# A change to a kernel

A Trainium2 kernel in raw Bass. Each change is traced through the code before it is run; then its result is given, and at the end why.

## The reference

~~~python
import numpy as np
import jax
import jax.numpy as jnp
def _softmax(x, axis=-1):
    return jax.nn.softmax(x, axis=axis)
def _gelu(x):
    return jax.nn.gelu(x, approximate=True)
def _silu(x):
    return jax.nn.silu(x)
def _sigmoid(x):
    return jax.nn.sigmoid(x)
def _layernorm(x, axis=-1, eps=1e-05):
    m = jnp.mean(x, axis=axis, keepdims=True)
    v = jnp.var(x, axis=axis, keepdims=True)
    return (x - m) / jnp.sqrt(v + eps)
def _scatter_add(tgt, idx, src, axis=0):
    return tgt.at[idx].add(src)
def _segment_sum(src, seg, n):
    return jax.ops.segment_sum(src, seg, n)
kernel_name = 'mk_seq_postln_d1_jaxref_r4_0c1eed'
def setup_inputs(seed: int=0):
    np.random.seed(seed)
    _w = jnp.asarray
    def _L0_attn_setup():
        import jax, jax.numpy as jnp
        import numpy as np
        B, T, D = (8, 1024, 256)
        LN_EPS = 1e-05
        def _diagonal_ssm_layer(x, Wd, bd, Wi, bi, gamma, beta):
            decays = jax.nn.sigmoid(jnp.einsum('btd,de->bte', x, Wd) + bd)
            inj = jnp.einsum('btd,de->bte', x, Wi) + bi
            def step(h, di):
                d, i = di
                h = d * h + i
                return (h, h)
            h0 = jnp.zeros((x.shape[0], x.shape[2]), dtype=x.dtype)
            _, states = jax.lax.scan(step, h0, (decays.transpose(1, 0, 2), inj.transpose(1, 0, 2)))
            states = states.transpose(1, 0, 2)
            mean = jnp.mean(states, axis=-1, keepdims=True)
            var = jnp.var(states, axis=-1, keepdims=True)
            normed = (states - mean) * jax.lax.rsqrt(var + LN_EPS) * gamma + beta
            return normed + x
        key = jax.random.key(seed)
        k0, k1, k2 = jax.random.split(key, 3)
        scale = 0.02
        x = jax.random.normal(k0, (B, T, D), dtype=jnp.float32)
        Wd = jax.random.normal(k1, (D, D), dtype=jnp.float32) * scale
        bd = jnp.full((D,), 1.4, dtype=jnp.float32)
        Wi = jax.random.normal(k2, (D, D), dtype=jnp.float32) * scale
        bi = jnp.zeros((D,), dtype=jnp.float32)
        gamma = jnp.ones((D,), dtype=jnp.float32)
        beta = jnp.zeros((D,), dtype=jnp.float32)
        return {'x': x, 'Wd': Wd, 'bd': bd, 'Wi': Wi, 'bi': bi, 'gamma': gamma, 'beta': beta}
    _L0_attn_in = _L0_attn_setup()
    def _L0_ffn_setup():
        import jax, jax.numpy as jnp
        import numpy as np
        E, K = (8, 4)
        B, S, D = (4, 256, 256)
        H = D * 2 * 4 // 3
        def _swiglu(u, w1, w2, w3):
            h = jnp.einsum('...d,hd->...h', u, w1)
            v = jnp.einsum('...d,hd->...h', u, w2)
            return jnp.einsum('...h,dh->...d', jax.nn.sigmoid(h) * h * v, w3)
        key = jax.random.key(seed)
        ks = jax.random.split(key, 9)
        std = 0.02
        return {'x': jax.random.normal(ks[0], (B, S, D), jnp.float32), 'Wg': jax.random.normal(ks[1], (E, D), jnp.float32) * std, 'routing_bias': jnp.zeros((E,), jnp.float32), 'W1': jax.random.normal(ks[2], (E, H, D), jnp.float32) * std, 'W2': jax.random.normal(ks[3], (E, H, D), jnp.float32) * std, 'W3': jax.random.normal(ks[4], (E, D, H), jnp.float32) * std, 'Ws1': jax.random.normal(ks[5], (H, D), jnp.float32) * std, 'Ws2': jax.random.normal(ks[6], (H, D), jnp.float32) * std, 'Ws3': jax.random.normal(ks[7], (D, H), jnp.float32) * std}
    _L0_ffn_in = _L0_ffn_setup()
    _d = {'L0_attn_x': _L0_attn_in['x'], 'L0_attn_Wd': _L0_attn_in['Wd'], 'L0_attn_bd': _L0_attn_in['bd'], 'L0_attn_Wi': _L0_attn_in['Wi'], 'L0_attn_bi': _L0_attn_in['bi'], 'L0_attn_gamma': _L0_attn_in['gamma'], 'L0_attn_beta': _L0_attn_in['beta'], 'L0_ffn_Wg': _L0_ffn_in['Wg'], 'L0_ffn_routing_bias': _L0_ffn_in['routing_bias'], 'L0_ffn_W1': _L0_ffn_in['W1'], 'L0_ffn_W2': _L0_ffn_in['W2'], 'L0_ffn_W3': _L0_ffn_in['W3'], 'L0_ffn_Ws1': _L0_ffn_in['Ws1'], 'L0_ffn_Ws2': _L0_ffn_in['Ws2'], 'L0_ffn_Ws3': _L0_ffn_in['Ws3']}
    _x0 = _d['L0_attn_x']
    _d['L0_attn_x'] = jax.random.normal(jax.random.fold_in(jax.random.key(seed), 1), (2, 2048, 256), dtype=_x0.dtype)
    del _x0
    return _d
def reference(L0_attn_x, L0_attn_Wd, L0_attn_bd, L0_attn_Wi, L0_attn_bi, L0_attn_gamma, L0_attn_beta, L0_ffn_Wg, L0_ffn_routing_bias, L0_ffn_W1, L0_ffn_W2, L0_ffn_W3, L0_ffn_Ws1, L0_ffn_Ws2, L0_ffn_Ws3):
    def _L0_attn_ref(x, Wd, bd, Wi, bi, gamma, beta):
        import jax, jax.numpy as jnp
        import numpy as np
        B, T, D = (8, 1024, 256)
        LN_EPS = 1e-05
        def _diagonal_ssm_layer(x, Wd, bd, Wi, bi, gamma, beta):
            decays = jax.nn.sigmoid(jnp.einsum('btd,de->bte', x, Wd) + bd)
            inj = jnp.einsum('btd,de->bte', x, Wi) + bi
            def step(h, di):
                d, i = di
                h = d * h + i
                return (h, h)
            h0 = jnp.zeros((x.shape[0], x.shape[2]), dtype=x.dtype)
            _, states = jax.lax.scan(step, h0, (decays.transpose(1, 0, 2), inj.transpose(1, 0, 2)))
            states = states.transpose(1, 0, 2)
            mean = jnp.mean(states, axis=-1, keepdims=True)
            var = jnp.var(states, axis=-1, keepdims=True)
            normed = (states - mean) * jax.lax.rsqrt(var + LN_EPS) * gamma + beta
            return normed + x
        return _diagonal_ssm_layer(x, Wd, bd, Wi, bi, gamma, beta)
    def _L0_ffn_ref(x, Wg, routing_bias, W1, W2, W3, Ws1, Ws2, Ws3):
        import jax, jax.numpy as jnp
        import numpy as np
        E, K = (8, 4)
        B, S, D = (4, 256, 256)
        H = D * 2 * 4 // 3
        def _swiglu(u, w1, w2, w3):
            h = jnp.einsum('...d,hd->...h', u, w1)
            v = jnp.einsum('...d,hd->...h', u, w2)
            return jnp.einsum('...h,dh->...d', jax.nn.sigmoid(h) * h * v, w3)
        gate = jnp.einsum('bsd,ed->bse', x, Wg) + routing_bias
        _, top_idx = jax.lax.top_k(gate, K)
        mask = jax.nn.one_hot(top_idx, E, dtype=gate.dtype).sum(-2)
        masked_gate = jnp.where(mask > 0, gate, -jnp.inf)
        probs = jax.nn.softmax(masked_gate, axis=-1)
        weights = probs * mask
        out = _swiglu(x, Ws1, Ws2, Ws3)
        h1 = jnp.einsum('bsd,ehd->ebsh', x, W1)
        h2 = jnp.einsum('bsd,ehd->ebsh', x, W2)
        eo = jnp.einsum('ebsh,edh->ebsd', jax.nn.sigmoid(h1) * h1 * h2, W3)
        out = out + jnp.einsum('ebsd,bse->bsd', eo, weights)
        return out
    x = L0_attn_x
    x = _layernorm(x + _L0_attn_ref(x, L0_attn_Wd, L0_attn_bd, L0_attn_Wi, L0_attn_bi, L0_attn_gamma, L0_attn_beta), axis=-1)
    x = _layernorm(x + _L0_ffn_ref(x, L0_ffn_Wg, L0_ffn_routing_bias, L0_ffn_W1, L0_ffn_W2, L0_ffn_W3, L0_ffn_Ws1, L0_ffn_Ws2, L0_ffn_Ws3), axis=-1)
    return x
_drawn_inputs = setup_inputs
def setup_inputs(seed=0):
    import zlib
    import numpy as np
    out = dict(_drawn_inputs(seed))
    spreads = {'L0_attn_bd': (1.399999976158142, 0.2),
     'L0_attn_bi': (0.0, 0.1),
     'L0_attn_gamma': (1.0, 0.2),
     'L0_attn_beta': (0.0, 0.1),
     'L0_ffn_routing_bias': (0.0, 0.8)}
    factors = {'L0_ffn_Wg': 5.618,
     'L0_ffn_W1': 4.065,
     'L0_ffn_W2': 3.999,
     'L0_ffn_W3': 4.004,
     'L0_ffn_Ws1': 3.615,
     'L0_ffn_Ws2': 3.563,
     'L0_ffn_Ws3': 3.561}
    for name, (base, spread) in spreads.items():
        noise = np.random.default_rng([zlib.crc32(name.encode()), seed]).standard_normal(out[name].shape)
        drawn = base * np.exp(spread * noise) if base else spread * noise
        out[name] = jnp.asarray(drawn.astype(out[name].dtype))
    for name, factor in factors.items():
        out[name] = (out[name] * factor).astype(out[name].dtype)
    return out
~~~

## The kernel

This version passes the check below. Parts that the changes do not touch are left out, as marked.

~~~python
from contextlib import ExitStack
import numpy as np
import concourse.bass as bass
from concourse import mybir
P = 128
ALU = mybir.AluOpType
ACT = mybir.ActivationFunctionType
F32 = mybir.dt.float32
F16 = mybir.dt.float16
U32 = mybir.dt.uint32
AX_X = mybir.AxisListType.X
I32 = mybir.dt.int32
LN_EPS = 1e-5
TT = 512
JT = TT // P
TB = 256
JB = TB // P
XS = 16.0
WS = 64.0
# ... lines 20 to 23 left out
class Tally:
    def __init__(self, eng, sem, per_turn=0, turn=0):
        self.eng, self.sem, self.base, self.n = eng, sem, turn * per_turn, 0
    def add(self, ins):
        self.n += 1
        return ins.then_inc(self.sem, 1)
    def wait(self):
        self.eng.wait_ge(self.sem, self.base + self.n)
def build(nc, xT, x_tok, small, wpack, out):
    E1 = wpack.shape[0]
    E = E1 - 1
    K = 4
    N, D = x_tok.shape
    B = 2
    H = 682
    FC, REM, KD = dims(H, D)
    NC = FC + 1
    NT = N // P
# ... lines 42 to 44 left out
    NS = N // TB
    S1 = 9
    S2 = NS - S1
    NR = K * N // TB + E
    MW = KD * (2 * FC + 1) * P
# ... lines 50 to 56 stand in the diff
    BIG = 32768.0
    OG, OB, OR, OC, OGW = 0, D, 2 * D, 2 * D + E, 2 * D + E + 4
    OW = OGW + KD * E
    SM = OW + 2 * KD * D
    NG = K * N // P + E
    assert small.shape[1] == SM and KD == 2 and B == 2 and JB == 2 and NG * P < BIG
    assert HVS == 4 and NC == 6
    assert NT < FIELD and NR < FIELD and (NG + 1) * FIELD ** 2 < 1 << 24
    OWN = [[], [0, 1], [2], [3], [4], [], [5, 6]]
# ... lines 66 to 73 stand in the diff
            return ctx.enter_context(nc.sbuf_tensor(name, shape, dt))
        def sem(name):
            return ctx.enter_context(nc.semaphore(name))
        sm = sb("sm", [P, SM], F32)
# ... lines 78 to 86 stand in the diff
        def jd(n):
            return work[:, n, :].rearrange("p (j d) -> p j d", j=JT)
        xt, dec, inj, st, u, zr, yb = ([v(2 * n + b) for b in range(B)]
# ... lines 90 to 96 stand in the diff
        carry = sb("carry", [P, B, KD], F32)
        stat = sb("stat", [P, 8, 6], F32)
        mv1 = [sb(f"mv1{b}", [P, JT, 2], F32) for b in range(B)]
        mv2 = [sb(f"mv2{b}", [P, JT, 2], F32) for b in range(B)]
        ve = sb("ve", [P, JT], F32)
        rs1 = [sb(f"rs1{b}", [P, JT], F32) for b in range(B)]
        rs2 = [sb(f"rs2{b}", [P, JT], F32) for b in range(B)]
        gate = sb("gate", [P, NT, E], F32)
        top = sb("top", [P, NT, 8], F32)
        topi = sb("topi", [P, NT, 8], U32)
        topf = sb("topf", [P, NT, K], F32)
        ex = sb("ex", [P, NT, E], F32)
        es = sb("es", [P, NT], F32)
        iota_e = sb("iota_e", [P, E], F32)
        iota_r = sb("iota_r", [P, 1], F32)
        mask = sb("mask", [P, NT, E], F32)
        mask_h = sb("mask_h", [P, NT, E], F16)
        seg = sb("seg", [P, E, NT], F32)
# ... lines 115 to 121 stand in the diff
        cnt_i = sb("cnt_i", [P, 3, E], I32)
        pair_n = sb("pair_n", [P, E // 2], F32)
        blocks = sb("blocks", [P, E], I32)
# ... lines 125 to 129 left out
        wshared = sb("wshared", [P, 2 * (MW + DW)], F16)
# ... lines 131 to 133 left out
        wa, w3 = zip(*[weight_set(f) for f in
                       [work[:, w * SETW:(w + 1) * SETW, :].rearrange("p n f -> p (n f)").bitcast(F16)
                        for w in range(2)] + [wshared]])
        SH = 2
        xb = ([sb(f"xb{n}", [P, 2 * KD, TB], F16) for n in range(2)]
              + [sb(f"xb_odd{n}", [P, 2 * KD, TB], F16) for n in range(2)]
              + [sb(f"xb_half{n}", [P, 2 * KD, P], F16) for n in range(2)])
        sil = sb("sil", [P, SLOTS, TB], F32)
        g32 = sb("g32", [P, SLOTS, TB], F32)
# ... lines 143 to 151 stand in the diff
        na = sb("na", [P, 8], F32)
        nb = sb("nb", [P, 8], F32)
        psA = ctx.enter_context(nc.psum_tensor("psA", [P, 4, 512], F32))
        psB = ctx.enter_context(nc.psum_tensor("psB", [P, 2, 512], F32))
        psC = ctx.enter_context(nc.psum_tensor("psC", [P, 2, 512], F32))
# ... lines 157 to 160 left out
        x_loaded = [sem(f"x_loaded{b}") for b in range(B)]
        weights_loaded = sem("weights_loaded")
        bases_written = sem("bases_written")
# ... lines 164 to 170 stand in the diff
        dve_steps = sem("dve_steps")
        states_ready = sem("states_ready")
# ... lines 173 to 193 left out
        mask_ready = sem("mask_ready")
        ranks_ready = sem("ranks_ready")
# ... lines 196 to 202 stand in the diff
        up_weights_ready = sem("up_weights_ready")
        xb_loaded = sem("xb_loaded")
        spare_filled = sem("spare_filled")
# ... lines 206 to 209 left out
        gated_low_ready = sem("gated_low_ready")
        down_ready = sem("down_ready")
# ... lines 212 to 218 stand in the diff
        out_stored = sem("out_stored")
        block = ctx.enter_context(nc.Block())
        gamma = sm[:, OG:OG + D]
        beta = sm[:, OB:OB + D]
        rb = sm[:, OR:OR + E]
        bd = sm[:, OC:OC + 2]
        bi = sm[:, OC + 2:OC + 4]
        wg = sm[:, OGW:OGW + KD * E]
        wdi = sm[:, OW:OW + 2 * KD * D].rearrange("p (w k e) -> p w k e", w=2, k=KD)
        NCONST = 12
        steps = range(NSTEP)
        def tok(s):
            return (s % B) * (N // B) + s // B * TT
        def counted(eng, sem_, value):
# ... lines 233 to 239 stand in the diff
        def expert_row(eng, e):
            word = eng.value_load(blocks[0:1, bass.ds(e, 1)], min_val=1, max_val=(NG + 1) * FIELD ** 2 - 1)
            groups = eng.snap(word & (FIELD - 1), min_val=1, max_val=NT)
            first = eng.snap((word >> FIELD_BITS) & (FIELD - 1), min_val=0, max_val=NR)
            group = eng.snap(word >> (2 * FIELD_BITS), min_val=0, max_val=NG) if eng in moves_rows else None
            return eng.snap(groups >> 1), eng.snap(groups & 1), first, group
        def pair_rows(eng, p):
            if eng in moves_rows:
                return [expert_row(eng, 2 * p + w) for w in range(2)]
            word = eng.value_load(pairs[0:1, bass.ds(p, 1)], min_val=1, max_val=(NT + 1) * FIELD ** 2 - 1)
            first = eng.snap(word & (FIELD - 1), min_val=0, max_val=NR)
            n = [eng.snap((word >> FIELD_BITS) & (FIELD - 1), min_val=1, max_val=NT),
# ... lines 252 to 258 left out
        def expert_blocks(eng, w, row, run):
            full, half, first, group = row
            double = eng.snap(full >> 1)
            odd = eng.snap(full & 1)
            def rows_from(n):
                return None if group is None else group + JB * n
            with eng.If(double > 0):
                with eng.Fori(0, double) as i:
                    for slot in range(2):
                        run(TB, first + (2 * i + slot), rows_from(2 * i + slot), slot)
            with eng.If(odd > 0):
                done = eng.snap(2 * double)
                run(TB, eng.snap(first + done), None if group is None else eng.snap(group + JB * done), 2 + w)
            with eng.If(half > 0):
                run(P, eng.snap(first + full), None if group is None else eng.snap(group + JB * full), 4 + w)
# ... lines 274 to 277 left out
        LOTS = [i for i in range(S2) if FINISH[i]]
        ORDER = []
        for i in range(S2):
            ORDER += [q for q in dict.fromkeys([S1 + i] + FINISH[i]) if q not in ORDER]
        assert sorted(ORDER) == list(range(NS))
        def experts(eng, run, first=None):
            with eng.Fori(0, E // 2) as p:
                pair = pair_rows(eng, p)
                for w in range(2):
                    if first:
                        first(2 * p + w)
                    expert_blocks(eng, w, pair[w], lambda T, b, group, slot: run(w, T, b, group, slot))
        @block.sync
        def _(sp):
            sp.dma_start(sm[:, OW:SM], small[:, OW:SM]).then_inc(wdi_loaded, 16)
# ... lines 293 to 314 stand in the diff
                sp.dma_start(xt[s % B], xT[:, :, tok(s):tok(s) + TT]).then_inc(xT_loaded[s % B], 16)
            def load_residual(s):
                if s >= B:
                    sp.wait_ge(first_normed, s - B + 1)
                sp.dma_start(u[s % B], x_tok[tok(s):tok(s) + TT, :].rearrange("(j p) d -> p j d", p=P))\
                    .then_inc(x_loaded[s % B], 16)
            load_turned(0)
            sp.dma_start(sm[:, 0:OW], small[:, 0:OW]).then_inc(small_loaded, 16)
# ... lines 323 to 335 left out
            sp.wait_ge(y_low_ready, NSTEP)
            for i in range(1, S1):
                load_shared(i, i, early_slot(i))
# ... lines 339 to 350 stand in the diff
                        sp.wait_ge(scattered[e][i], 16 * NT // 2)
                if e < 2:
                    sp.wait_ge(pads_written[e], 16 * (E - 1 if e else 1))
                expert_blocks(sp, e % 2, expert_row(sp, e), load_rows)
            r = blocks_until(sp, E - 1)
            for i in range(S1, NS):
                load_shared(r + i, i, late_slot(i))
        @block.gpsimd
        def _(pool):
# ... lines 360 to 363 left out
            pool.affine_select(out=ident[:, :], in_=ident[:, :], compare_op=ALU.not_equal, fill=1.0, base=0,
                               pattern=[[-1, P]], channel_multiplier=1).then_inc(consts_ready, 1)
            pool.affine_select(out=tri[:, :], in_=tri[:, :], compare_op=ALU.is_gt, fill=0.0, base=0,
                               pattern=[[1, P]], channel_multiplier=-1).then_inc(consts_ready, 1)
            pool.memset(seg[:, :, 0:1], 0.0).then_inc(consts_ready, 1)
            pool.memset(ones[:, :], 1.0).then_inc(consts_ready, 1)
            pool.memset(one8[:, :], 1.0).then_inc(consts_ready, 1)
            pool.memset(zeros[:, :], 0.0).then_inc(consts_ready, 1)
            pool.memset(neg_half[:, :], -0.5).then_inc(consts_ready, 1)
            pool.memset(carry[:, :, :], 0.0).then_inc(consts_ready, 1)
            pool.memset(g_hi[:, :, :], 0.0).then_inc(consts_ready, 1)
            pool.memset(w3[SH][:, 1, FC * D:DW], 0.0).then_inc(consts_ready, 1)
            pool.iota(iota_e[:, :], pattern=[[1, E]], base=0, channel_multiplier=0,
                      allow_small_or_imprecise_dtypes=True).then_inc(consts_ready, 1)
            pool.iota(iota_r[:, :], pattern=[[P, 1]], base=0, channel_multiplier=1,
                      allow_small_or_imprecise_dtypes=True).then_inc(consts_ready, 1)
            pool.sem_inc(down_read, 1)
            pool.sem_inc(gated_ready, HVS)
            pool.sem_inc(gated_low_ready, SLOTS)
            pool.sem_inc(rows_stored, 16)
            pool.wait_ge(small_loaded, 16)
            pool.wait_ge(consts_ready, NCONST)
            t = Tally(pool, pool_steps)
            def rstd(mv, rs, mv_sem, s, rs_sem):
# ... lines 388 to 392 left out
                pool.sem_inc(rs_sem, 1)
# ... lines 394 to 424 left out
            for s in steps:
# ... lines 426 to 436 left out
                if 1 <= s <= len(pieces):
                    low_part(t, SH, *pieces[s - 1])
                    if s == 4:
                        t.wait()
                        pool.sem_inc(up_weights_ready, 1)
                    if s == len(pieces):
                        t.wait()
                        pool.sem_inc(weight_set_ready, 1)
                        fetch(1)
            low_rows(NSTEP - 1)
            def convert(n, w):
# ... lines 448 to 455 left out
                pool.sem_inc(weight_set_ready, 1)
# ... lines 457 to 460 left out
            for w in range(2):
                last = pool.memset(w3[w][:, 1, FC * D:DW], 0.0)
            last.then_inc(consts_ready, 1)
            pool.wait_ge(consts_ready, NCONST + 1)
# ... lines 465 to 470 stand in the diff
                    if n > 1:
# ... lines 472 to 515 stand in the diff
                    counted(pool, down_ready, done + S1)
                    convert(e + 3, e % 2)
                    if e + 4 <= E:
                        fetch(e + 4)
                if e >= E - K:
                    counted(pool, rows_stored, done * 16 + 16)
                    combine(e - (E - K))
        @block.scalar
        def _(act):
# ... lines 525 to 536 left out
            def copies(s, rest=True):
# ... lines 538 to 540 left out
                act.activation(y_hl[:, g0:g0 + JT, 0, :], yb[b], ACT.Copy, scale=XS).then_inc(y_high_ready, 1)
                if s:
                    act.wait_ge(y_low_ready, s)
                act.activation(low_room[:, :, :], yb[b], ACT.Copy, scale=XS).then_inc(y_scaled, 1)
                act.wait_ge(yT_turned, s + 1)
                act.activation(yT, psC[:, :, :], ACT.Copy).then_inc(yT_ready, 1)
                if rest:
                    copy_y(s)
            def copy_y(s):
                g0 = tok(s) // P
                act.activation(y[:, g0:g0 + JT, :], yb[s % B], ACT.Copy).then_inc(y_copied, 1)
            def twice(s):
                act.wait_ge(x_loaded[s % B], 16 * (s // B) + 16)
                act.activation(u[s % B], u[s % B], ACT.Copy, scale=2.0).then_inc(x_doubled, 1)
# ... lines 555 to 565 left out
            def ffn_block(g, T=TB, ahead=None, beside=None):
                def silu(c):
# ... lines 568 to 570 left out
                    r0 = 0 if c < FC else R2
                    act.activation(sil[r0:r0 + n, c % SLOTS, 0:T], psA[0:n, c % HVS, 0:T], ACT.Silu,
                                   scale=1.0 / (XS * WS)).then_inc(silu_ready, 1)
                def high(c):
                    act.wait_ge(gated_ready, NC * g + c + 1 + HVS)
                    n = P if c < FC else REM
                    act.activation(g_hi[0:n, c, 0:T], g32[0:n, c % SLOTS, 0:T], ACT.Copy).then_inc(gated_high_ready, 1)
# ... lines 578 to 582 left out
                for c in range(first, NC):
# ... lines 584 to 587 left out
                        silu(c)
                    else:
                        silu(c)
# ... lines 591 to 602 stand in the diff
                    .then_inc(rows_stored, 16)
            ffn_block(0, ahead=lambda: copies(NSTEP - 1, rest=False))
            copy_y(NSTEP - 1)
            ffn_block(1)
            act.wait_ge(shifted_ready, 1)
            act.activation(ex[:, :, :], ex[:, :, :], ACT.Exp).then_inc(exps_ready, 1)
            act.activation(nmv[:, 0, 0:2], bd, ACT.Silu).then_inc(table_loaded, 1)
            act.wait_ge(table_loaded, 1)
# ... lines 611 to 617 stand in the diff
                if part == 0:
                    act.wait_ge(lot_ready, lot + 1)
                groups = list(enumerate(q * JB + j for q in FINISH[LOTS[lot]] for j in range(JB)))
                for a, n in groups[part * len(groups) // parts:(part + 1) * len(groups) // parts]:
                    act.activation(y[:, n, :], y[:, n, :], ACT.Identity, scale=nr[:, a:a + 1], bias=nb[:, a:a + 1])\
                        .then_inc(groups_normed, 1)
            def store(lot):
                act.wait_ge(groups_normed, JB * sum(len(FINISH[i]) for i in LOTS[:lot + 1]))
                pairs = FINISH[LOTS[lot]]
                for run in [[q for q in pairs if q >= S1], [q for q in pairs if q < S1]]:
                    if run:
                        q, m = run[0], len(run)
                        act.dma_start(out[q * TB:(q + m) * TB, :].rearrange("(j p) d -> p j d", p=P),
                                      y[:, q * JB:(q + m) * JB, :]).then_inc(out_stored, 16)
                        stored[0] += 1
            for i in range(S2):
                lot = LOTS.index(i - 2) if i - 2 in LOTS else None
# ... lines 635 to 642 left out
        def _(pe):
            pe.wait_ge(wdi_loaded, 16)
            def products(s, ms=range(KD)):
                b = s % B
                pe.wait_ge(xT_loaded[b], 16 * (s // B) + 16)
                for m in ms:
                    for w in range(2):
# ... lines 650 to 652 left out
                        for k in range(KD):
                            last = pe.matmul(psA[:, q, :], wdi[:, w, k, m * P:(m + 1) * P], xt[b][:, k, :],
                                             start=(k == 0), stop=(k == KD - 1))
                        last.then_inc(products_ready, 1)
            def states(s):
                b = s % B
                pe.wait_ge(states_ready, 2 * s + 2)
                for h in range(2):
                    if s:
                        pe.wait_ge(states_read, 2 * (s - 1) + h + 1)
                    for j in range(2):
                        for m in range(KD):
                            t0 = (2 * h + j) * P
                            last = pe.transpose(psB[:, h, j * D + m * P:j * D + (m + 1) * P],
                                                st[b][:, m, t0:t0 + P], ident[:, :])
                    last.then_inc(states_turned, 1)
            def y_turned(s):
# ... lines 670 to 673 left out
                for k in range(KD):
                    for j in range(JT):
                        last = pe.transpose(psC[:, k, j * P:(j + 1) * P], yb[b][:, j, k * P:(k + 1) * P], ident[:, :])
                last.then_inc(yT_turned, 1)
            def gates(s):
                pe.wait_ge(yT_ready, s + 1)
                for j in range(JT):
                    for k in range(KD):
                        last = pe.matmul(psC[:, 0, j * E:(j + 1) * E], yT[:, k, j * P:(j + 1) * P],
                                         wg[:, k * E:(k + 1) * E], start=(k == 0), stop=(k == KD - 1))
                last.then_inc(logits_summed, 1)
# ... lines 685 to 689 left out
            def up(w, g, chunks, T=TB, slot=0):
                W = wa[w][:, :, :].rearrange("p s (k c n) -> p s k c n", k=KD, n=P)
                def side(dst, ci):
                    for k in range(KD):
                        for n, (ws, xs_) in enumerate([(0, 0), (0, 1), (1, 0)]):
# ... lines 695 to 701 stand in the diff
                    last = side(psA[:, c % HVS, 0:T], 2 * c)
                    if c < FC:
                        last = side(psA[:, c % HVS, TB:TB + T], 2 * c + 1)
                    last.then_inc(up_ready, 1)
            def down(w, g, T=TB):
                W3 = w3[w][:, :, :].rearrange("p s (c d) -> p s c d", d=D)
                pe.wait_ge(down_read, g + 1)
                for c in range(NC):
                    pe.wait_ge(gated_low_ready, NC * g + c + 1 + SLOTS)
                    for j in range(T // P):
                        o = psB[:, j, 0:D]
# ... lines 713 to 716 left out
                        else:
                            r = R2 + REM
                            for ws in range(2):
                                last = pe.matmul(o, g_hi[0:r, c, j * P:(j + 1) * P], W3[0:r, ws, c, :],
                                                 start=False, stop=(ws == 1))
                last.then_inc(down_ready, 1)
# ... lines 723 to 728 left out
            pe.wait_ge(consts_ready, NCONST)
# ... lines 730 to 768 left out
        def _(dve):
            dve.wait_ge(small_loaded, 16)
            dve.wait_ge(consts_ready, NCONST)
            t = Tally(dve, dve_steps)
            def scan(s, m):
# ... lines 774 to 779 left out
                dve.tensor_tensor_scan(st[b][:, m, :], dec[b][:, m, :], inj[b][:, m, :], carry[:, b, m:m + 1],
                                       ALU.mult, ALU.add).then_inc(states_ready, 1)
# ... lines 782 to 828 left out
            def logits(s):
                g0 = tok(s) // P
                dve.wait_ge(logits_summed, s + 1)
                dve.tensor_tensor(gate[:, g0:g0 + JT, :], psC[:, 0, 0:JT * E].rearrange("p (t e) -> p t e", e=E),
                                  rb.unsqueeze(1).to_broadcast([P, JT, E]), ALU.add).then_inc(logits_ready, 1)
# ... lines 834 to 837 left out
            def largest():
# ... lines 839 to 845 left out
            def choose():
# ... lines 847 to 852 left out
                tek = hot.rearrange("p (t e k) -> p t e k", e=E, k=K)
                t.add(dve.tensor_tensor(tek, te(iota_e[:, :]).unsqueeze(3).to_broadcast([P, NT, E, K]),
                                        topf[:, :, :].unsqueeze(2).to_broadcast([P, NT, E, K]), ALU.is_equal))
                t.wait()
                t.add(dve.reduce_sum(mask[:, :, :], tek, axis=AX_X))
                t.wait()
                dve.tensor_copy(mask_h[:, :, :], mask[:, :, :]).then_inc(mask_ready, 1)
            def count():
                dve.wait_ge(exps_ready, 1)
                t.add(dve.tensor_tensor(ex[:, :, :], ex[:, :, :], mask[:, :, :], ALU.mult))
                t.wait()
# ... lines 864 to 869 stand in the diff
                t.add(dve.tensor_tensor_scan(inc[:, :, :].rearrange(flat), seg[:, :, :].rearrange(flat),
                                             tot[:, :, :].rearrange(flat), 0.0, ALU.mult, ALU.add))
                t.wait()
                t.add(dve.tensor_scalar(cnt_i[:, 0, :], inc[:, :, NT - 1], 1.0, P - 1.0, ALU.mult, ALU.add))
# ... lines 874 to 879 left out
                t.add(dve.tensor_tensor_scan(upto, one8[:, :], ngroup, 0.0, ALU.mult, ALU.add))
# ... lines 881 to 904 left out
            def places():
# ... lines 906 to 908 left out
                t.add(dve.scalar_tensor_tensor(inc[:, :, :], start.unsqueeze(2).to_broadcast([P, E, NT]), float(P),
                                               inc[:, :, :], ALU.mult, ALU.add))
                t.wait()
                t.add(dve.tensor_tensor(key[:, :, :], psC[:, 1, 0:NT * E].rearrange("p (t e) -> p t e", e=E),
                                        inc[:, :, :].rearrange("p e t -> p t e"), ALU.add))
                t.wait()
                t.add(dve.tensor_scalar(key[:, :, :], key[:, :, :], -1.0, BIG, ALU.mult, ALU.add))
                t.wait()
                t.add(dve.tensor_tensor(key[:, :, :], key[:, :, :], mask[:, :, :], ALU.mult))
                t.wait()
                for n in range(NT):
                    ins = dve.max(top[:, n, :], key[:, n, :])
                t.add(ins)
# ... lines 922 to 928 stand in the diff
                t.add(dve.tensor_scalar(pad[:, :], pad[:, :], 1.0 - P, None, ALU.add))
                t.wait()
                t.add(dve.tensor_tensor(pad2[:, :], pad[:, :], limit, ALU.is_ge))
# ... lines 932 to 947 stand in the diff
                    dve.wait_ge(silu_ready, NC * g + c + 1)
                    r0, n = (0, P) if c < FC else (R2, REM)
                    src = psA[:, c % HVS, TB:TB + T] if c < FC else psA[R2:R2 + REM, c % HVS, 0:T]
                    dve.scalar_tensor_tensor(g32[0:n, c % SLOTS, 0:T], src, 1.0 / (XS * WS),
                                             sil[r0:r0 + n, c % SLOTS, 0:T], ALU.mult, ALU.mult).then_inc(gated_ready, 1)
                def low(c):
                    dve.wait_ge(gated_high_ready, NC * g + c + 1)
                    if c < FC:
                        dst, n = g_lo[:, c, 0:T], P
                    else:
                        dst, n = g_hi[R2:R2 + REM, c, 0:T], REM
                    dve.tensor_tensor(dst, g32[0:n, c % SLOTS, 0:T], g_hi[0:n, c, 0:T], ALU.subtract)\
# ... lines 960 to 965 left out
            def add_shared(g, i):
# ... lines 967 to 970 left out
                ins.then_inc(down_read, 1)
            t = Tally(dve, dve_steps)
# ... lines 973 to 980 left out
                    logits(s - 1)
            ffn_block(0)
# ... lines 983 to 989 stand in the diff
            for g in range(6, S1):
                ffn_block(g)
                add_shared(g, g)
            dve.wait_ge(blocks_ready, 1)
            experts(dve, lambda w, T, b, group, slot: ffn_block(b + S1, T))
            r = blocks_until(dve, E - 1)
            t = Tally(dve, norm_steps)
            def finish(lot, pairs):
                groups = [y[:, q * JB + j, :] for q in pairs for j in range(JB)]
                m = len(groups)
                if lot:
                    dve.wait_ge(groups_normed, JB * sum(len(FINISH[i]) for i in LOTS[:lot]))
# ... lines 1002 to 1014 left out
                t.add(dve.tensor_scalar(r_.bitcast(I32), a.bitcast(I32), -1.0, float(0x5f3759df), ALU.mult, ALU.add))
                for _ in range(3):
                    t.wait()
                    t.add(dve.tensor_tensor(a, r_, r_, ALU.mult))
                    t.wait()
                    t.add(dve.scalar_tensor_tensor(a, a, -0.5, v, ALU.mult, ALU.mult))
                    t.wait()
# ... lines 1022 to 1037 stand in the diff
def pack(a):
    x = np.asarray(a["L0_attn_x"])
    B, T, D = x.shape
    x_tok = np.ascontiguousarray(x.reshape(B * T, D))
    xT = np.ascontiguousarray(x_tok.T.reshape(D // P, P, B * T).transpose(1, 0, 2))
    def cols(v):
        return np.asarray(v).reshape(D // P, P).T
    def rows(m):
        m = np.asarray(m)
        return m.reshape(D // P, P, -1).transpose(1, 0, 2).reshape(P, -1)
# ... lines 1048 to 1056 left out
    FC, REM, KD = dims(H, D)
# ... lines 1058 to 1080 left out
~~~

## The check

Each version is built for the chip and then run in the instruction-level simulator with its race detector on. The run must end, and the outputs must be finite and agree with the reference within bounds. A version can fail by a data race, a semaphore race, a deadlock, NaN or inf, wrong values, a read of memory that it has not written, or a refusal by the build. The simulator fills memory that was never written with NaN and refuses most reads of bytes that still belong to an earlier tile.

## Change 1, to the kernel above

~~~diff
--- before.py
+++ after.py
@@ -50,7 +50,7 @@
     DW = NC * D
     HVS = 4
     SLOTS = 3
-    GS = 4
+    GS = 2
     FIELD_BITS = 7
     FIELD = 1 << FIELD_BITS
     R2 = 64
@@ -66,8 +66,10 @@
     EXTRA = [0, 2, 2, 3, 2, 0, 0]
     assert OWN[-1]
     assert len(EXTRA) == S2 and sum(EXTRA) == S1 and sorted(sum(OWN, [])) == list(range(S2))
-    eo = nc.dram_tensor("rows_by_place", [NG * P, D], F32, kind="Internal").ap()
-    xs = eo.bitcast(F16)
+    RW = 2 * D + 2 * E
+    xs = nc.dram_tensor("rows_by_place", [NG * P, RW], F16, kind="Internal").ap()
+    xs_weights = xs[:, 2 * D:RW].bitcast(F32)
+    eo = nc.dram_tensor("results_by_place", [NG * P, D], F32, kind="Internal").ap()
     ctx = ExitStack()
     with ctx:
         def sb(name, shape, dt):
@@ -78,9 +80,11 @@
         ident = sb("ident", [P, P], F32)
         tri = sb("tri", [P, P], F16)
         ones = sb("ones", [P, P], F16)
-        zeros = sb("zeros", [P, D], F32)
+        zeros = sb("zeros", [P, RW], F16)
         y = sb("y", [P, NT, D], F32)
-        y_hl = sb("y_hl", [P, NT, 2, D], F16)
+        y_rows = sb("y_rows", [P, NT, RW], F16)
+        y_hl = y_rows[:, :, 0:2 * D].rearrange("p n (s d) -> p n s d", s=2)
+        y_weights = y_rows[:, :, 2 * D:RW].bitcast(F32)
         work = sb("work", [P, 15, KD * TT], F32)
         def kt(n):
             return work[:, n, :].rearrange("p (k t) -> p k t", k=KD)
@@ -90,7 +94,6 @@
                                        for n, v in enumerate((kt, kt, kt, kt, jd, jd, jd)))
         yT = kt(14)
         hot = work[:, 10, :]
-        hot2 = work[:, 11, :]
         SETW = (MW + DW) // (KD * TT) + 1
         assert 2 * SETW <= 10
         neg_half = sb("neg_half", [P, JT], F32)
@@ -115,7 +118,6 @@
         tot = sb("tot", [P, E, NT], F32)
         inc = sb("inc", [P, E, NT], F32)
         key = sb("key", [P, NT, E], F32)
-        wk = sb("wk", [P, NT, K], F32)
         place = sb("place", [P, K, NT], U32)
         one8 = sb("one8", [P, E], F32)
         cnt = sb("cnt", [P, 8, E], F32)
@@ -143,9 +145,10 @@
         g_hi = sb("g_hi", [P, NC, TB], F16)
         g_lo = sb("g_lo", [P, FC, TB], F16)
         eb = sb("eb", [P, JB, D], F32)
-        back = sb("back", [P, GS, D], F32)
-        low_room = back
-        assert GS == JT
+        low_room = sb("low_room", [P, JT, D], F32)
+        row_weights = ([sb(f"row_weights{n}", [P, JB, E], F32) for n in range(2)]
+                       + [sb(f"row_weights_odd{n}", [P, JB, E], F32) for n in range(2)]
+                       + [sb(f"row_weights_half{n}", [P, 1, E], F32) for n in range(2)])
         nmv = sb("nmv", [P, 8, 2], F32)
         nv = sb("nv", [P, 8], F32)
         nr = sb("nr", [P, 8], F32)
@@ -164,7 +167,6 @@
         consts_ready = sem("consts_ready")
         pool_steps = sem("pool_steps")
         convert_steps = sem("convert_steps")
-        scale_steps = sem("scale_steps")
         products_ready = sem("products_ready")
         products_read = sem("products_read")
         table_loaded = sem("table_loaded")
@@ -196,7 +198,7 @@
         blocks_ready = sem("blocks_ready")
         places_ready = sem("places_ready")
         pad_places_ready = sem("pad_places_ready")
-        row_weights_ready = sem("row_weights_ready")
+        payload_ready = sem("payload_ready")
         scattered = [[sem(f"scattered{k}_{i}") for i in range(2)] for k in range(K)]
         pads_written = [sem(f"pads_written{n}") for n in range(2)]
         weight_set_ready = sem("weight_set_ready")
@@ -212,7 +214,6 @@
         down_read = sem("down_read")
         rows_stored = sem("rows_stored")
         rows_gathered = [sem(f"rows_gathered{q}") for q in range(GS)]
-        rows_added = sem("rows_added")
         lot_ready = sem("lot_ready")
         norm_steps = sem("norm_steps")
         groups_normed = sem("groups_normed")
@@ -233,7 +234,7 @@
             eng.wait_ge(sem_, value)
             eng.sem_inc(passed, 1)
         def one_row(ap, t):
-            return ap[:, bass.ds(t, 1), :, :].rearrange("p a s d -> p (a s d)")
+            return ap[:, bass.ds(t, 1), 0:2 * D].rearrange("p a d -> p (a d)")
         def one(ap, t):
             return ap[:, bass.ds(t, 1), :].rearrange("p a d -> p (a d)")
         moves_rows = (nc.sync, nc.scalar)
@@ -293,22 +294,23 @@
             spare = K * N
             def fill_spare():
                 sp.wait_ge(consts_ready, NCONST)
-                sp.dma_start(eo[spare:NG * P, :].rearrange("(n p) d -> p n d", p=P),
-                             zeros[:, :].unsqueeze(1).to_broadcast([P, NG - spare // P, D])).then_inc(spare_filled, 16)
+                sp.dma_start(xs[spare:NG * P, :].rearrange("(n p) d -> p n d", p=P),
+                             zeros[:, :].unsqueeze(1).to_broadcast([P, NG - spare // P, RW])).then_inc(spare_filled, 16)
             def room_for(b):
                 if not isinstance(b, int):
-                    counted(sp, xb_loaded, 32 * b)
+                    counted(sp, xb_loaded, 48 * b)
                     counted(sp, up_ready, NC * (b - 1))
                     return
                 if b > 0:
-                    sp.wait_ge(xb_loaded, 32 * b)
+                    sp.wait_ge(xb_loaded, 48 * b)
                 if b > 1:
                     sp.wait_ge(up_ready, NC * (b - 1))
             def load_shared(b, i, slot):
                 room_for(b)
                 for j in range(JB):
                     sp.dma_start_transpose(out=xb[slot][:, :, j * P:(j + 1) * P],
-                                           in_=one_row(y_hl, JB * i + j)).then_inc(xb_loaded, 16)
+                                           in_=one_row(y_rows, JB * i + j)).then_inc(xb_loaded, 16)
+                sp.sem_inc(xb_loaded, 16)
             def load_turned(s):
                 if s >= B:
                     sp.wait_ge(products_ready, 4 * (s - B) + 4)
@@ -339,12 +341,17 @@
             sp.wait_ge(blocks_ready, 1)
             def load_rows(T, b, group, slot):
                 room_for(S1 + b)
-                for j in range(T // P):
+                J = T // P
+                for j in range(J):
                     r0 = nc.s_assert_within(sp.snap((group + j) * P), 0, (NG - 1) * P)
-                    sp.dma_start_transpose(out=xb[slot][:, :, j * P:(j + 1) * P], in_=xs[bass.ds(r0, P), :])\
+                    sp.dma_start_transpose(out=xb[slot][:, :, j * P:(j + 1) * P], in_=xs[bass.ds(r0, P), 0:2 * D])\
                         .then_inc(xb_loaded, 16)
-                if T < TB:
+                if J < JB:
                     sp.sem_inc(xb_loaded, 16)
+                counted(sp, down_read, S1 + b)
+                r0 = nc.s_assert_within(sp.snap(group * P), 0, (NG - J) * P)
+                sp.dma_start(row_weights[slot][:, :, :],
+                             xs_weights[bass.ds(r0, T), :].rearrange("(j p) e -> p j e", p=P)).then_inc(xb_loaded, 16)
             for e in range(E):
                 if e < K:
                     for i in range(2):
@@ -465,6 +472,7 @@
             convert(1, 0)
             fetch(2)
             pool.wait_ge(places_ready, 1)
+            pool.wait_ge(payload_ready, 1)
             pool.wait_ge(spare_filled, 16)
             for k in range(K):
                 for n in range(NT):
@@ -472,44 +480,36 @@
                         pool.wait_ge(scattered[k][n % 2], 16 * (n // 2))
                     pool.indirect_dma_start(
                         out=xs, out_offset=bass.IndirectOffsetOnAxis(ap=place[:, k, n:n + 1], axis=0),
-                        in_=y_hl[:, n, :, :].rearrange("p s d -> p (s d)"), in_offset=None).then_inc(scattered[k][n % 2], 16)
+                        in_=y_rows[:, n, :], in_offset=None).then_inc(scattered[k][n % 2], 16)
                 if k < 2:
                     if k == 0:
                         pool.wait_ge(pad_places_ready, 1)
                     for e in ([0], range(1, E))[k]:
                         pool.indirect_dma_start(
                             out=xs, out_offset=bass.IndirectOffsetOnAxis(ap=pad_at[:, e:e + 1], axis=0),
-                            in_=zeros[:, :].bitcast(F16), in_offset=None, bounds_check=NG * P - 1, oob_is_err=False)\
+                            in_=zeros[:, :], in_offset=None, bounds_check=NG * P - 1, oob_is_err=False)\
                             .then_inc(pads_written[k], 16)
                 if k == 1:
                     convert(2, 1)
                     fetch(3)
             pool.wait_ge(blocks_ready, 1)
-            t3 = Tally(pool, scale_steps)
             turn = [0]
             def gather(k, n):
-                q = turn[0] % GS
-                if turn[0] >= GS:
-                    pool.wait_ge(rows_added, turn[0] - GS + 1)
+                m = turn[0]
+                q = m % GS
+                if m >= GS:
+                    pool.wait_ge(rows_gathered[q], 16 * (m // GS))
                 pool.indirect_dma_start(
-                    out=back[:, q, :], out_offset=None, in_=eo,
-                    in_offset=bass.IndirectOffsetOnAxis(ap=place[:, k, n:n + 1], axis=0)).then_inc(rows_gathered[q], 16)
+                    out=y[:, n, :], out_offset=None, in_=eo,
+                    in_offset=bass.IndirectOffsetOnAxis(ap=place[:, k, n:n + 1], axis=0), compute_op=ALU.add)\
+                    .then_inc(rows_gathered[q], 16)
                 turn[0] += 1
-            def add_rows(k, n, m):
-                q = m % GS
-                pool.wait_ge(rows_gathered[q], 16 * (m // GS + 1))
-                t3.add(pool.tensor_scalar(back[:, q, :], back[:, q, :], wk[:, n, k:k + 1], 1.0, ALU.mult, ALU.mult))
-                t3.wait()
-                pool.tensor_tensor(y[:, n, :], y[:, n, :], back[:, q, :], ALU.add).then_inc(rows_added, 1)
             def combine(k):
-                order = list(range(NT)) if k < K - 1 else [n for q in ORDER for n in range(q * JB, (q + 1) * JB)]
-                for a, n in enumerate(order):
+                if k == 0:
+                    pool.wait_ge(down_read, S1 + 1)
+                order = range(NT) if k < K - 1 else [n for q in ORDER for n in range(q * JB, (q + 1) * JB)]
+                for n in order:
                     gather(k, n)
-                    if a >= GS - 1:
-                        add_rows(k, order[a - GS + 1], turn[0] - GS)
-                for a in range(NT - GS + 1, NT):
-                    add_rows(k, order[a], turn[0] - NT + a)
-            pool.wait_ge(row_weights_ready, 1)
             for e in range(E):
                 done = blocks_until(pool, e)
                 if e + 2 < E:
@@ -591,12 +591,16 @@
                         high(c - first)
                 for c in range(NC - first, NC):
                     high(c)
-            def expert_rows(w, T, b, group, slot):
+            def expert_rows(e, T, b, group, slot):
                 ffn_block(b + S1, T)
+                act.wait_ge(xb_loaded, 48 * (b + S1) + 48)
                 act.wait_ge(down_ready, b + S1 + 1)
                 act.wait_ge(rows_stored, 16 * b + 16)
                 J = T // P
-                act.activation(eb[:, 0:J, :], psB[:, 0:J, 0:D], ACT.Copy).then_inc(down_read, 1)
+                for j in range(J):
+                    last = act.activation(eb[:, j, :], psB[:, j, 0:D], ACT.Copy,
+                                          scale=row_weights[slot][:, j, e:e + 1])
+                last.then_inc(down_read, 1)
                 act.wait_ge(down_read, b + S1 + 2)
                 r0 = nc.s_assert_within(act.snap(group * P), 0, (NG - J) * P)
                 act.dma_start(eo[bass.ds(r0, T), :].rearrange("(j p) d -> p j d", p=P), eb[:, 0:J, :])\
@@ -611,7 +615,9 @@
             for g in range(2, S1):
                 ffn_block(g)
             act.wait_ge(blocks_ready, 1)
-            experts(act, expert_rows)
+            for e in range(E):
+                expert_blocks(act, e % 2, expert_row(act, e),
+                              lambda T, b, group, slot: expert_rows(e, T, b, group, slot))
             r = blocks_until(act, E - 1)
             stored = [0]
             def norm_groups(lot, part, parts):
@@ -695,7 +701,7 @@
                             last = pe.matmul(dst, W[:, ws, k, ci, :], xb[slot][:, KD * xs_ + k, 0:T],
                                              start=(k == 0 and n == 0), stop=(k == KD - 1 and n == 2))
                     return last
-                pe.wait_ge(xb_loaded, 32 * g + 32)
+                pe.wait_ge(xb_loaded, 48 * g + 48)
                 for c in chunks:
                     before = c - 4 if c >= 4 else (c + 4 if c + 4 < NC else c) - NC
                     pe.wait_ge(gated_ready, NC * g + before + 1 + HVS)
@@ -864,6 +870,10 @@
                 t.add(dve.reduce_sum(es[:, :], ex[:, :, :], axis=AX_X))
                 t.wait()
                 t.add(dve.reciprocal(es[:, :], es[:, :]))
+                t.wait()
+                dve.scalar_tensor_tensor(y_weights, ex[:, :, :], 1.0 / WS,
+                                         es[:, :].unsqueeze(2).to_broadcast([P, NT, E]), ALU.mult, ALU.mult)\
+                    .then_inc(payload_ready, 1)
                 dve.wait_ge(ranks_ready, 1)
                 t.add(dve.tensor_copy(tot[:, :, :], psC[:, 1, NT * E:2 * NT * E].rearrange("p (t e) -> p e t", e=E)))
                 t.wait()
@@ -922,7 +932,7 @@
                 t.wait()
                 dve.tensor_scalar(place[:, :, :], top[:, :, 0:K].rearrange("p t k -> p k t"), -1.0, BIG,
                                   ALU.mult, ALU.add).then_inc(places_ready, 1)
-            def weights():
+            def pads():
                 t.add(dve.tensor_scalar(limit, upto, float(P), None, ALU.mult))
                 t.add(dve.tensor_tensor(pad[:, :], tail, iota_r[:, :].to_broadcast([P, E]), ALU.add))
                 t.wait()
@@ -932,16 +942,6 @@
                 t.wait()
                 dve.scalar_tensor_tensor(pad_at[:, :], pad2[:, :], BIG, pad[:, :], ALU.mult, ALU.add)\
                     .then_inc(pad_places_ready, 1)
-                t.add(dve.scalar_tensor_tensor(ex[:, :, :], ex[:, :, :], 1.0 / WS,
-                                               es[:, :].unsqueeze(2).to_broadcast([P, NT, E]), ALU.mult, ALU.mult))
-                tke = hot.rearrange("p (t k e) -> p t k e", e=E, k=K)
-                tke2 = hot2.rearrange("p (t k e) -> p t k e", e=E, k=K)
-                t.add(dve.tensor_tensor(tke, key[:, :, :].unsqueeze(2).to_broadcast([P, NT, K, E]),
-                                        top[:, :, 0:K].unsqueeze(3).to_broadcast([P, NT, K, E]), ALU.is_equal))
-                t.wait()
-                t.add(dve.tensor_tensor(tke2, tke, ex[:, :, :].unsqueeze(2).to_broadcast([P, NT, K, E]), ALU.mult))
-                t.wait()
-                dve.reduce_sum(wk[:, :, :], tke2, axis=AX_X).then_inc(row_weights_ready, 1)
             def ffn_block(g, T=TB):
                 def gated(c):
                     dve.wait_ge(gated_low_ready, NC * g + c + 1)
@@ -983,7 +983,7 @@
             logits(NSTEP - 1)
             add_shared(0, 0)
             t = Tally(dve, route_steps)
-            for g, part in enumerate((largest, choose, count, places, weights), start=1):
+            for g, part in enumerate((largest, choose, count, places, pads), start=1):
                 part()
                 ffn_block(g)
                 add_shared(g, g)
@@ -1022,16 +1022,18 @@
                     t.add(dve.scalar_tensor_tensor(r_, a, 1.5, r_, ALU.add, ALU.mult))
                 t.wait()
                 dve.scalar_tensor_tensor(nb[:, 0:m], mean, -1.0, r_, ALU.mult, ALU.mult).then_inc(lot_ready, 1)
-            summed = (K - 1) * NT
+            def gathered(q):
+                for m in range((K - 1) * NT + JB * q, (K - 1) * NT + JB * (q + 1)):
+                    dve.wait_ge(rows_gathered[m % GS], 16 * (m // GS + 1))
             for i in range(S2):
                 g = r + S1 + i
                 ffn_block(g)
                 if i - 1 in LOTS:
                     lot = FINISH[i - 1]
-                    dve.wait_ge(rows_added, summed + JB * (max(ORDER.index(q) for q in lot) + 1))
+                    gathered(max(ORDER.index(q) for q in lot))
                     counted(dve, down_read, g + 1)
                     finish(LOTS.index(i - 1), lot)
-                dve.wait_ge(rows_added, summed + JB * (ORDER.index(S1 + i) + 1))
+                gathered(ORDER.index(S1 + i))
                 add_shared(g, S1 + i)
             counted(dve, down_read, g + 2)
             finish(len(LOTS) - 1, FINISH[S2 - 1])
~~~

### Trace

1. Hunks in order.
 - `GS` goes 4 to 2.
 - `xs` becomes its own DRAM tensor [NG*P, 528] F16 and `eo` a separate [NG*P, 256] F32. `xs_weights` is an F32 view of columns 512:528.
 - `zeros` becomes F16 [P, 528]. `y_rows` holds `y_hl` plus `y_weights`.
 - `hot2`, `wk`, `back`, `scale_steps`, `rows_added` and `row_weights_ready` go. `low_room` becomes separate; `row_weights` (six slots) and `payload_ready` are new.
 - `one_row` slices 0:512.
 - `fill_spare` uses `xs`. `xb_loaded` counts 48 per block.
 - `load_rows` gains a `down_read` wait and a weight DMA.
 - Pool waits `payload_ready`, scatters 528-wide rows, and gathers with `compute_op=ALU.add` straight into `y`.
 - ACT scales per group while evacuating `psB`, with experts unrolled.
 - PE waits `48 * g + 48`.
 - DVE writes `y_weights` in `count`; `weights` becomes `pads`; `gathered` replaces the `rows_added` waits.

2. Shapes. D=256 and E=8, so RW = 512+16 = 528 F16 = 1056 bytes. The F32 view starts at byte 1024, step 264 words, 8 words long: aligned. In `y_rows` group n starts at 1056n = 33*32n, so the transpose sources keep 32-byte steps. `y_hl` stays [P,32,2,256].

3. Space: `y_rows` +1024, `zeros` +32, `row_weights` 4*64+2*32 = 320, `wk` -512; `back` and `low_room` swap 4096 for 4096. Net growth is about 0.9 KiB. The total cannot be formed, because allocations are left out.

4. Does every scattered byte have a writer? Columns 0:512 come from the ACT high copy and the low rows, as before. Columns 512:528 come from `dve.scalar_tensor_tensor(y_weights, ex..., es...)`, which follows a new `t.wait()` on the reciprocal and the earlier waits on masked `ex`. Pool's `pool.wait_ge(payload_ready, 1)` stands before the first scatter. Unselected experts get weight 0 through the mask product. The 1/WS factor moved from `wk` to here, so it applies once.

5. Does the payload write collide with SP's transposes of `y_rows` during shared blocks 1 to 8? Those read columns 0:512 and the write covers 512:528 of each group; no byte is common.

6. DRAM fill: pads and spare rows are written 528 wide from `zeros`, now a plain F16 operand, so pad weights are 0. `spare_filled` precedes the scatter. SP waits `scattered[e][i]` and `pads_written` before expert e's loads, so the weight DMA, after them on SP, sees landed bytes. `eo` rows read by gathers are at `place`, all stored by ACT behind `rows_stored`.

7. Count of `xb_loaded`. A shared block gives 16+16 from DMAs plus `sp.sem_inc(xb_loaded, 16)` = 48. A full expert block gives 32 plus 16 for weights. A half block gives 16, the `sem_inc` 16, and 16. The early `sem_inc` can come before the DMAs land, but PE waits for the full `48 * g + 48`, and `room_for(b)` waits 48*b before any DMA of block b. Block 0: 0 to 48; block 1: waits 48, reaches 96; block 9 (first expert): waits 432, reaches 480. No other block's increments can stand in.

8. Reuse of `row_weights[slot]`. Slots 0 and 1 alternate inside a pair loop; the next expert's pair loop restarts at 0, two blocks later at least. Slots 2+w and 4+w recur only two experts on, with at least one block of the other parity between (counts have min 1). So distance is at least 2. Pool starts `down_read` at 1, and block g raises it to g+2, so `counted(sp, down_read, S1 + b)` means block S1+b-2 is evacuated. ACT's increment sits on the last of its activations; ScalarE is strict FIFO, so the j=0 read is covered too.

9. Can that new wait hang SP? For b=2 SP needs 11, ACT's evacuation of expert block 0. PE's `up` of block 11 cannot run ahead anyway: chunk 0 waits `gated_ready` of block 10's chunk 4, hence ACT's silu in block 10, hence ACT finished `expert_rows` for block 9. Nothing that block 9 needs comes from SP's block 11 load. For b=0 the value 9 means shared block 7, added by DVE without help from this DMA. The cycle does not exist.

10. ACT's new loop. `expert_row(act, e)` with a Python e is the form SP runs. `e % 2` yields the same slots as SP and PE. Lambdas run at once inside `expert_blocks`, so e is current. `act.wait_ge(xb_loaded, 48 * (b + S1) + 48)` orders the weight read. The scale operand is [P,1] F32; the Trainium skill says ACTIVATE takes scale as a per-partition pointer, and no page singles out `Copy` against it, though Copy has its own operand handling. Partition p of group j in `row_weights` matches partition p of `psB[:, j]`, since both use "(j p)". Slot 4+w has one group and T=128.

11. `eb` is rewritten after `rows_stored >= 16*b+16`, and the store waits ACT's own `down_read`. PE's next `down` also waits `down_read`, so `psB` is read and written in turn.

12. Accumulating gathers. The Trainium skill places accumulate on SWDGE only; these are issued from Pool, F32 to F32, no cast. It also warns that nothing holds the bytes between an accumulate's read and write, so two touches of one `y[:, n, :]` must be separated by a semaphore. For m the wait is 16*(m//2) on parity m%2: m=2 waits 16 on q=0 (m=0 landed); m=3 waits 16 on q=1; m=33 waits 256 on q=1 (16 earlier ones). At issue of m everything up to m-2 has landed; only m-1 may be in flight. Is m-1 ever the same n? Boundaries: m=31 is n=31, m=32 is n=0. From k=2 to k=3: m=95 is n=31, and m=96 is `ORDER[0]` = S1 = 9, so n=18. Never the same.

13. Other writers of `y`. DVE's shared adds 0 to 8 finish before `pool.wait_ge(down_read, S1 + 1)` = 10 passes (1 initial + 9). ACT's `copy_y` precedes expert evacuations in its FIFO, whose stores Pool awaits. Late adds: `gathered(ORDER.index(S1 + i))` for i=0 checks m=96 (q=0, 16*49) and m=97 (q=1, 16*49), both parities, so all passes over those two groups have landed. The last index 15 checks m=126 and 127, 16*64 = 1024, the totals. A lot uses the maximum index, covering its early pairs.

14. Removed waits: `rows_added` protected `back`, which is gone, and DVE's reads, now under `gathered`. `row_weights_ready` protected `wk`, also gone. `pads` still increments `pad_places_ready`. Uses of the removed names in unseen lines cannot be checked.

15. Weighing: no ordering fault or miscount follows from the printed lines. The riskiest access is the accumulate into `y`, closed by `pool.wait_ge(rows_gathered[q], 16 * (m // GS))` and `gathered`. The remaining doubt is the builder's acceptance of `compute_op` on a gather and of a pointer scale on `Copy`. The forecast is a pass.

Verdict before the run: it passes the check (chance of passing: 78 in 100).

### Result

The version produced NaN or inf.

~~~text
NonfiniteError: y_rows has 17 nan elements, 0.025153882575757576%
~~~

## Trying a fix

The message names `y_rows`; 17 elements are 0.02515 percent of 67584, which is 128 partitions times `RW` = 528, one group. Pool's scatter reads exactly that with `in_=y_rows[:, n, :]`. The change put F32 weights from `y_weights` into columns 512 to 527, but the scatter still reads the row as F16. The low half of an F32 mantissa can be any 16 bits, and an F16 exponent of all ones makes it a NaN. Four selected experts on 128 partitions give 512 such halves; about one in 32 would match, near 17. The bytes are right, their type is wrong. The scatter needs a type in which payload and rows are both finite. F32 fits: a pair of finite F16 values cannot have an all-ones F32 exponent. The zero pads are safe either way, and SP already reads weights as F32.

~~~diff
--- before.py
+++ after.py
@@ -480,6 +480,6 @@
                         pool.wait_ge(scattered[k][n % 2], 16 * (n // 2))
                     pool.indirect_dma_start(
-                        out=xs, out_offset=bass.IndirectOffsetOnAxis(ap=place[:, k, n:n + 1], axis=0),
-                        in_=y_rows[:, n, :], in_offset=None).then_inc(scattered[k][n % 2], 16)
+                        out=xs.bitcast(F32), out_offset=bass.IndirectOffsetOnAxis(ap=place[:, k, n:n + 1], axis=0),
+                        in_=y_rows[:, n, :].bitcast(F32), in_offset=None).then_inc(scattered[k][n % 2], 16)
                 if k < 2:
                     if k == 0:
~~~

Both sides become 264 F32 words, the same 1056 bytes per row, so no cast occurs and the row offsets stay the same. The weights are finite F32 and the F16 pairs are finite when read as F32. No count, wait or space total moves. The transposes stop at column 512 and never see the payload. What remains is code that the failed run had not reached: the weight load, the scaled evacuation and the accumulating gathers, whose waits hold on paper. Chance of passing: 84 in 100.

The patched version passed the check.

The pass confirms that viewing the scatter in F32 satisfies the check and that the later loads, scaled copies and accumulating gathers pass. It was not run on a chip. The same bytes move in the same order, so the patch only quiets the check and gives up nothing. The pad scatter stays F16 over zeros and needs no mending. The cause's "makes it a NaN" is too strong: a zero mantissa gives infinity.

## Why change 1 failed

The deciding rule, which the failing count and the pass bear out, is that the simulator tests the source of this scatter for NaN in the dtype of the operand, not in the dtype in which the bytes were written.

The stored bytes were already correct. The Trainium skill's page on DMA gives memcpy as the default operation, and source and destination had the same dtype, so no cast occurs. Before the change the scatter moved only `y_hl`, genuine F16, and the weights stayed in F32 `wk`.

The trace in hindsight. Step 4 states nothing false, but it stops short. It asked "does every scattered byte have a writer?", found `dve.scalar_tensor_tensor(y_weights, ex..., es...)` with its waits, and did not ask in which dtype the scatter reads those bytes. Finite FP32 weights need not be finite when their halves are read as F16. Step 2 had the F32 view of the F16 columns in hand, yet checked only its shape and alignment.

The printed lines suffice: `sb("y_rows", [P, NT, RW], F16)`, the `.bitcast(F32)`, and the scatter's `in_=y_rows[:, n, :]`. The check lists NaN or inf among its failures, so this was a visible risk.

Step 15 is right that no ordering fault or miscount follows, but it ranked the accumulate into `y` as the riskiest access, left the dtype of the scatter's source out of its remaining doubts, and so wrongly forecast a pass. Its doubt about the builder is answered by the failing version, which reached a simulator message, so the build had accepted the accumulating gather and the pointer scale on `Copy`. The patched version keeps both and passes, in line with steps 10 and 12.

To carry over. When a change packs FP32 data into an F16 buffer and moves whole rows in the F16 dtype, check what the halves of each word look like in the dtype of every reading operand. Where a row read as F32 carries pairs of finite F16 values, those words cannot show NaN.
